# A change to a kernel

A Trainium2 kernel in raw Bass. Each change is traced through the code before it is run; then its result is given, and at the end why.

## The inputs

The reference program's inputs, by name, type and shape:

~~~text
x: float32 [3125, 256]
src: int32 [100000]
dst: int32 [100000]
edge_type_8: int32 [100000]
edge_weight: float32 [100000]
node_vec: float32 [3125]
L0_gnn_W1: float32 [256, 128]
L0_gnn_b1: float32 [128]
L0_gnn_W2: float32 [128, 64]
L0_gnn_b2: float32 [64]
L0_gnn_W3: float32 [64, 128]
L0_gnn_b3: float32 [128]
L0_gnn_W4: float32 [128, 256]
L0_gnn_b4: float32 [256]
L1_gnn_gat_w: float32 [256, 256]
L1_gnn_gat_a_src: float32 [4, 64]
L1_gnn_gat_a_tgt: float32 [4, 64]
L1_gnn_gat_b: float32 [256]
L1_gnn_ln_local_g: float32 [256]
L1_gnn_ln_local_b: float32 [256]
L1_gnn_ln_global_g: float32 [256]
L1_gnn_ln_global_b: float32 [256]
L1_gnn_ln2_g: float32 [256]
L1_gnn_ln2_b: float32 [256]
L1_gnn_in_proj_w: float32 [512, 256]
L1_gnn_conv_w: float32 [256, 4]
L1_gnn_conv_b: float32 [256]
L1_gnn_x_proj_w: float32 [48, 256]
L1_gnn_dt_proj_w: float32 [256, 16]
L1_gnn_dt_proj_b: float32 [256]
L1_gnn_A_log: float32 [256, 16]
L1_gnn_D_param: float32 [256]
L1_gnn_out_proj_w: float32 [256, 256]
L1_gnn_wl: float32 [256, 256]
L1_gnn_wg: float32 [256, 256]
L1_gnn_ff1_w: float32 [512, 256]
L1_gnn_ff1_b: float32 [512]
L1_gnn_ff2_w: float32 [256, 512]
L1_gnn_ff2_b: float32 [256]
L2_gnn_weights: float32 [3, 8, 256, 256]
L2_gnn_roots: float32 [3, 256, 256]
L2_gnn_biases: float32 [3, 256]
L3_gnn_W: float32 [256, 128]
L3_gnn_attn_l: float32 [2, 64]
L3_gnn_attn_r: float32 [2, 64]
L3_gnn_gat_bias: float32 [128]
L3_gnn_lin_W: float32 [128, 256]
L3_gnn_lin_b: float32 [256]
~~~

## The kernel

This version passes the check below. Parts that the changes do not touch are left out, as marked.

~~~python
from contextlib import ExitStack
import concourse.bass as bass
from concourse import mybir
F32, BF16, F16, I32 = mybir.dt.float32, mybir.dt.bfloat16, mybir.dt.float16, mybir.dt.int32
ALU, ACT, AX = mybir.AluOpType, mybir.ActivationFunctionType, mybir.AxisListType
P = 128
N = 3125
D = 256
T = -(-N // P)
NP = T * P
E = 100000
C = -(-E // P)
# ... lines 13 to 16 left out
REL = 8
BANK = 512
# ... lines 19 to 21 left out
J = 400
NJ = NP // J
# ... lines 24 to 29 left out
WIDE = 4 * J
# ... lines 31 to 60 left out
    def sb(self, name, shape, dt=F32):
        return self.ctx.enter_context(self.nc.sbuf_tensor(f"{self.name}_{name}", shape, dt))
# ... lines 63 to 66 left out
    def sems(self, *names):
        return [self.sem(n) for n in names]
# ... lines 69 to 103 left out
def edge_tables(nc, g, src, dst, kind):
    full = E // P
    tail = E - full * P
    R = CT - 1
    H = NG // 2
    W = CT * P
    with Phase(nc, "edge") as ph:
# ... lines 111 to 133 left out
        s_fill, s_in, s_val, s_end, s_T, s_Tc, s_st, s_row, s_v, s_io, s_sp, s_fl = ph.sems(
            "fill", "in", "val", "end", "T", "Tc", "st", "row", "v", "io", "sp", "fl")
# ... lines 136 to 176 left out
        def _(act):
            act.wait_ge(s_T, 4)
            nc.scalar.copy(g.rows[:, :], psum[2][:, 0:W])
# ... lines 180 to 256 left out
def first_target_tile(nc, g, later):
    W = CT * P
    NB = NPAIR // PER
    with Phase(nc, "own0") as ph:
# ... lines 261 to 272 left out
        acc = [ph.ps(f"acc{k}", [P, BANK]) for k in range(4)]
        flag = ph.ps("flag", [P, 1])
        s_io, s_num, s_v, s_flag, s_few, s_mine, s_hot, s_used, s_sum, s_copied = ph.sems(
            "io", "num", "v", "flag", "few", "mine", "hot", "used", "sum", "copied")
# ... lines 277 to 281 left out
        def _(dve):
# ... lines 283 to 300 left out
            def batch(n, first, before, j):
                c = step_start(nc, first + j * Q)
                slot = dve.snap((before + j) % RING)
                dve.wait_ge(s_used, before + j + 1)
# ... lines 305 to 340 left out
        def _(pe):
            nc.tensor.matmul(flag[:, :], g.ones[0:1, :], g.few[0:1, 0:1], start=True, stop=True).then_inc(s_flag, 1)
            pe.sem_inc(s_used, RING)
            pe.sem_inc(s_copied, 4)
            regs = tile_registers(pe, "pair")
            def group(n, k, first, count, before):
                bank = acc[k % 4]
                pe.wait_ge(s_copied, n + 1)
                nc.tensor.matmul(bank[:, 0:W16], g.zeros[:, 0:P], g.zeros[:, 0:W16], start=True, stop=False)
                with pe.Fori(0, count, 1) as j:
# ... lines 351 to 356 left out
                    last.then_inc(s_used, 1)
# ... lines 358 to 362 left out
        def _(act):
            act.wait_ge(s_few, 1)
            for n in range(NPAIR):
                act.wait_ge(s_sum, n + 1)
                nc.scalar.activation(counts[:, :, n * GD:(n + 1) * GD], acc[n % 4][:, 0:W16].rearrange("p (h c) -> p h c", c=GD),
# ... lines 368 to 374 left out
    before, late = (eng.snap(r) for r in counted)
# ... lines 376 to 382 left out
def adjacency(nc, g):
    with Phase(nc, "adj") as ph:
# ... lines 385 to 394 left out
        acc = [ph.ps(f"acc{k}", [P, BANK]) for k in range(4)]
# ... lines 396 to 398 left out
        s_io, s_num, s_mine, s_hot, s_used, s_sum, s_copied, s_strip, s_tp, s_miss, s_post, s_v, s_m, s_mt = ph.sems(
            "io", "num", "mine", "hot", "used", "sum", "copied", "strip", "tp", "miss", "post", "v", "m", "mt")
# ... lines 401 to 412 left out
        def _(dve):
# ... lines 414 to 419 left out
            def batch(n, first, before, j):
                c = step_start(nc, first + j * Q)
                slot = dve.snap((before + j) % RING)
                dve.wait_ge(s_used, before + j + 1)
# ... lines 424 to 444 left out
            nc.vector.tensor_reduce(most[0:1, :], acc[0][0:1, 0:P], AX.X, ALU.max).then_inc(s_v, 1)
# ... lines 446 to 455 left out
        def _(pe):
            pe.sem_inc(s_used, RING)
# ... lines 458 to 461 left out
            def group(n, k, first, count, before):
                bank = acc[k % 4]
                pe.wait_ge(s_copied, n + 1)
                nc.tensor.matmul(bank[:, 0:W16], g.zeros[:, 0:P], g.zeros[:, 0:W16], start=True, stop=False)
                with pe.Fori(0, count, 1) as j:
# ... lines 467 to 472 left out
                    last.then_inc(s_used, 1)
# ... lines 474 to 503 left out
            nc.tensor.transpose(acc[0][0:1, 0:P], most[:, :], g.ident[:, :]).then_inc(s_mt, 1)
        @block.scalar
        def _(act):
# ... lines 507 to 514 left out
            def step(t, u, i):
                after = not isinstance(t, int)
                for k in range(PER):
# ... lines 518 to 520 left out
                    nc.scalar.copy(counts[u][:, :, k * GD:(k + 1) * GD],
                                   acc[k % 4][:, 0:W16].rearrange("p (t d) -> p t d", d=GD)).then_inc(s_copied, 1)
# ... lines 523 to 528 left out
                nc.scalar.copy(strip[u][:, :, :], counts[u][:, :, :]).then_inc(s_strip, 1)
# ... lines 530 to 563 left out
def turned_weights(nc, name, g, jobs):
    blocks = []
    for n, (w, out) in enumerate(jobs):
        O, I = w.shape
# ... lines 568 to 570 left out
    with Phase(nc, name) as ph:
# ... lines 572 to 587 left out
        def _(act):
            for b, (n, o, no, k, ni) in enumerate(blocks):
                act.wait_ge(s_t, b + 1)
                nc.scalar.copy(jobs[n][1][0:ni, k // P, o:o + no], tp[b % 4][0:ni, 0:no]).then_inc(s_c, 1)
def project(nc, name, g, x, weights, width, store, scale=None, extra=None, ones_at=None):
# ... lines 593 to 595 left out
    with Phase(nc, name) as ph:
# ... lines 597 to 602 left out
        s_st = ph.pool_sems(g, 2)
# ... lines 604 to 645 left out
        def _(act):
            def step(t, i, u):
                act.wait_ge(s_tp, t + 3)
                nc.scalar.copy(turned[u][:, :, :].rearrange("p k n -> p (k n)"), tp[u][:, :]).then_inc(s_turn, 1)
# ... lines 650 to 681 left out
def aggregate(nc, name, g, F, y, out, beside=None, y_dram=None):
    U = 5
    W = 3 * F
    with Phase(nc, name) as ph:
# ... lines 686 to 689 left out
        acc = [ph.ps(f"acc{u}", [P, BANK]) for u in range(U)]
        s_in = ph.sems(*(f"in{u}" for u in range(U)))
        s_free = ph.sems(*(f"free{u}" for u in range(U)))
        s_y, s_split, s_sum, s_out, s_v = ph.sems("y", "split", "sum", "out", "v")
# ... lines 694 to 711 left out
        def _(pe):
            for u in range(U):
                pe.sem_inc(s_free[u], 1)
            pe.sem_inc(s_out, U)
            pe.wait_ge(s_split, 1)
            with pe.Fori(0, T // U, 1) as i:
                count, before = strips_of(pe, i)
                for u in range(U):
                    pe.wait_ge(s_out, i * U + (u + 1))
                    nc.tensor.matmul(acc[u][:, 0:W], g.ident16[:, :],
                                     split[:, bass.ds(i * U + u, 1), :].rearrange("p t w -> p (t w)"), start=True, stop=False)
                    with pe.Fori(0, count, 1) as q:
                        pe.wait_ge(s_in[u], (before + q) * 16 + 16)
                        for s in range(T):
                            last = nc.tensor.matmul(acc[u][:, 0:W], strip[u][:, s * P:(s + 1) * P], split[:, s, :],
                                                    start=False, stop=False)
                        last.then_inc(s_free[u], 1)
                    nc.tensor.matmul(acc[u][:, 0:W], g.zeros[:, 0:P], g.zeros[:, 0:W], start=False, stop=True).then_inc(s_sum, 1)
        @block.scalar
        def _(act):
            with act.Fori(0, T // U, 1) as i:
                for u in range(U):
                    act.wait_ge(s_sum, i * U + (u + 1))
                    nc.scalar.copy(sums[:, bass.ds(i * U + u, 1), :].rearrange("p t w -> p (t w)"),
                                   acc[u][:, 0:W]).then_inc(s_out, 1)
        @block.vector
        def _(dve):
# ... lines 739 to 747 left out
            dve.wait_ge(s_out, U + T)
# ... lines 749 to 751 left out
class Norm:
    def __init__(self, ph, name):
# ... lines 754 to 756 left out
        self.s_var, self.s_std, self.s_rec, self.s_out = ph.sems(*(f"{name}_{n}" for n in ("var", "std", "rec", "out")))
    def dve(self, nc, dve, v, x, gain=None, shift=None, before=None, done=None):
# ... lines 759 to 774 left out
        def finish(k):
            a, b = GROUPS[k]
            dve.wait_ge(self.s_out, b)
# ... lines 778 to 791 left out
    def act(self, nc, act, x, before=None):
        for k in range(len(GROUPS) + 1):
# ... lines 794 to 799 left out
            if k:
                act.wait_ge(self.s_rec, k)
                for t in range(*GROUPS[k - 1]):
                    nc.scalar.activation(x[:, t, :], x[:, t, :], ACT.Identity, bias=self.less[:, t:t + 1],
                                         scale=self.std[:, t:t + 1]).then_inc(self.s_out, 1)
# ... lines 805 to 808 left out
def load_x(nc, g, x, x_dram, later):
    with Phase(nc, "loadx") as ph:
# ... lines 811 to 816 left out
        s_z, s_in, s_st, s_v, s_d = ph.sems("z", "in", "st", "v", "d")
# ... lines 818 to 821 left out
        def _(dve):
            nc.vector.memset(buf[:, whole, :], 0.0).then_inc(s_z, 1)
# ... lines 824 to 864 left out
        def _(sp):
            sp.wait_ge(s_z, 1)
# ... lines 867 to 872 left out
def gcn_stack(nc, g, x_dram, ranking, W1, b1, W2, b2, W3, b3, W4, b4, x_out):
    F = 64
    with Phase(nc, "gcn") as top:
# ... lines 876 to 923 left out
        with Phase(nc, "gcns") as st:
            y = st.sb("y", [P, T, F + 1])
            a64 = st.sb("a64", [P, T, F])
            a65 = st.sb("a65", [P, T, F + 1])
            y64 = st.sb("y64", [P, T, F])
            for n in range(4):
# ... lines 930 to 933 left out
                aggregate(nc, f"agg{n}", g, width, yy, a, ranking.part(n), y_dram if n == 0 else None)
# ... lines 935 to 961 left out
            with Phase(nc, "gcno") as ph:
# ... lines 963 to 968 left out
                s_in, s_v, s_a, s_t, s_c, s_m, s_r, s_o, s_st = ph.sems("in", "v", "a", "t", "c", "m", "r", "o", "st")
# ... lines 970 to 995 left out
                def _(act):
                    def before(group):
                        low = GROUPS[group + 1][0] if 0 < group < len(GROUPS) - 1 else 0 if group == 0 else T
                        high = GROUPS[min(group + 1, len(GROUPS) - 1)][1]
                        for k, pr in enumerate(pairs):
                            if low <= pr[0] < high:
                                act.wait_ge(s_t, k + 1)
                                nc.scalar.copy(turned[k % 2][:, 0:len(pr) * P], tp[k % 2][:, 0:len(pr) * P]).then_inc(s_c, 1)
# ... lines 1004 to 1021 left out
class Ranking:
# ... lines 1023 to 1027 left out
        self.before = ph.sb("before", [P, NP], BF16)
# ... lines 1029 to 1033 left out
    def keys(self):
        nc, g, key = self.nc, self.g, self.key
        whole = N // P
        with Phase(nc, "rankk") as ph:
# ... lines 1038 to 1042 left out
            s_in, s_k, s_st, s_kc, s_io, s_t, s_z = ph.sems("in", "k", "st", "kc", "io", "t", "z")
# ... lines 1044 to 1048 left out
            def _(sp):
                sp.wait_ge(s_z, 1)
# ... lines 1051 to 1064 left out
            def _(dve):
                nc.vector.memset(nrow[:, :], 1e30).then_inc(s_z, 1)
# ... lines 1067 to 1073 left out
    def part(self, n):
        nc, key = self.nc, self.key
        start, end = n * T // 4, (n + 1) * T // 4
        def work(dve):
            v = Tick(self.s_v[n], dve)
            with dve.Fori(0, end - start, 1) as i:
                v.loop(i, 3)
                at = bass.ds(i + start, 1)
                v(nc.vector.tensor_scalar(self.before[:, :], self.g.numbers[:, :], self.own[:, at], None, ALU.is_lt))
                v(nc.vector.scalar_tensor_tensor(self.same[:, :], key[:, :], self.keyc[:, at], self.before[:, :],
                                                 ALU.is_equal, ALU.mult))
                v(nc.vector.scalar_tensor_tensor(self.less[:, :], key[:, :], self.keyc[:, at], self.same[:, :],
                                                 ALU.is_lt, ALU.add, accum_out=self.rank[:, at]))
# ... lines 1087 to 1090 left out
def score_rows(nc, name, g, H, extra, row_dram, col0=0):
    W = extra.shape[2]
    half = [(0, 13), (13, T)]
    with Phase(nc, name) as ph:
        rows = [ph.sb(f"rows{k}", [13 * W, P]) for k in range(2)]
        tp = [ph.ps(f"tp{k}", [13 * W, P]) for k in range(2)]
        s_t, s_c, s_st = ph.sems("t", "c", "st")
# ... lines 1098 to 1109 left out
            for k, (a, b) in enumerate(half):
                sp.wait_ge(s_c, k + 1)
                for t in range(a, b):
                    sp.dma_start(row_dram[:, t * P:(t + 1) * P], rows[k][(t - a) * W:(t - a + 1) * W, :]).then_inc(s_st, 16)
            sp.wait_ge(s_st, 16 * T)
def attention(nc, name, g, H, pr_dram, scores, agg_dram, by_target, side=None):
    with Phase(nc, name) as top:
        rows_dram = nc.dram_tensor(f"{name}_scores", (2 * H, NP), F32).ap()
        m_dram = nc.dram_tensor(f"{name}_best", (H, NP), F32).ap()
        score_rows(nc, f"{name}s", g, H, scores, rows_dram)
        top_m = top.sb("m", [P, T, H])
        top_p = top.sb("mp", [P, 1])
        with Phase(nc, f"{name}m") as ph:
            srow = ph.sb("srow", [P, H, NP])
            gone = [ph.sb(f"gone{u}", [P, NP], BF16) for u in range(2)]
            junk = ph.sb("junk", [P, H, NP], BF16)
            top4 = ph.sb("top4", [P, 2, H])
            best = ph.sb("best", [P, T, H])
            s_row, s_used, s_v, s_x = ph.sems("row", "used", "v", "x")
            s_in = ph.sems("in0", "in1")
            if side:
                side_ph = ph.ctx.enter_context(Phase(nc, f"{name}i"))
                block = ph.block()
                side.beside(side_ph, block)
            else:
                block = ph.block()
            @block.sync
            def _(sp):
                sp.dma_start(srow[:, :, :].rearrange("p h n -> p (h n)"),
                             row(rows_dram[0:H, :].rearrange("h n -> (h n)"))).then_inc(s_row, 16)
                def step(t, i, u):
                    a = sp.snap(t * P) if not isinstance(t, int) else t * P
                    need = sp.snap(t + 1) if not isinstance(t, int) else t + 1
                    sp.wait_ge(s_used, need)
                    sp.sem_inc(g.waited, 1)
                    sp.dma_start(gone[u][:, :], g.absent[bass.ds(a, P), :]).then_inc(s_in[u], 16)
                with sp.Fori(0, T // 2, 1) as i:
                    step(2 * i, i, 0)
                    step(2 * i + 1, i, 1)
                step(T - 1, T // 2, 0)
            @block.vector
            def _(dve):
                dve.wait_ge(s_row, 16)
                dve.sem_inc(s_used, 2)
                def step(t, i, u):
                    dve.wait_ge(s_in[u], (i + 1) * 16)
                    dve.sem_inc(g.waited, 1)
                    for h in range(H):
                        last = nc.vector.tensor_tensor_reduce(out=junk[:, h, :], in0=srow[:, h, :], in1=gone[u][:, :], scale=1.0,
                                                              scalar=-3e38, op0=ALU.subtract, op1=ALU.max,
                                                              accum_out=top4[:, u, h:h + 1])
                    last.then_inc(s_x, 1)
                    dve.wait_ge(s_x, t + 1)
                    nc.vector.tensor_copy(best[:, bass.ds(t, 1), :].rearrange("p a h -> p (a h)"), top4[:, u, :]).then_inc(s_used, 1)
                with dve.Fori(0, T // 2, 1) as i:
                    step(2 * i, i, 0)
                    step(2 * i + 1, i, 1)
                step(T - 1, T // 2, 0)
                v = Tick(s_v, dve)
                dve.wait_ge(s_used, T + 2)
                if by_target:
                    v(nc.vector.tensor_scalar(top_m[:, :, :], best[:, :, :], 0.5 * NEG, -NEG, ALU.is_lt, ALU.mult))
                    v(nc.vector.tensor_tensor(best[:, :, :], best[:, :, :], top_m[:, :, :], ALU.add))
                v(nc.vector.tensor_tensor(best[:, :, :], best[:, :, :], scores[:, :, H:2 * H], ALU.add))
                v(nc.vector.scalar_tensor_tensor(top_m[:, :, :], best[:, :, :], 0.2, best[:, :, :], ALU.mult, ALU.max))
                if not by_target:
                    real = N - (T - 1) * P
                    v(nc.vector.tensor_reduce(top_p[:, :], top_m[:, 0:T - 1, :], AX.XY, ALU.max))
                    v(nc.vector.tensor_reduce(top4[0:real, 0, 0:1], top_m[0:real, T - 1, :], AX.X, ALU.max))
                    v(nc.vector.tensor_tensor(top_p[0:real, :], top_p[0:real, :], top4[0:real, 0, 0:1], ALU.max))
        if by_target:
            score_rows(nc, f"{name}t", g, H, top_m, m_dram)
        U = 3
        with Phase(nc, f"{name}x") as ph:
            t1 = ph.sb("t1", [P, H, NP])
            t2 = ph.sb("t2", [P, H, NP])
            s08 = ph.sb("s08", [P, T, H])
            s02 = ph.sb("s02", [P, T, H])
            allm = ph.sb("allm", [P, 1])
            allp = ph.sb("allp", [P, P])
# ... lines 1190 to 1196 stand in the diff
            s_in = ph.sems(*(f"in{u}" for u in range(U)))
            s_z, s_e, s_w, s_used, s_out, s_st = ph.sems("z", "e", "w", "used", "out", "st")
            s_mp, s_t2 = ph.sems("mp", "t2")
            spots = [(c, at, s) for c in range(0, NP, WIDE) for at in range(0, H, 2) for s in range(T)]
            Q_ALL = len(spots)
            PARTS = Q_ALL // T
            block = ph.block()
            @block.sync
            def _(sp):
                if not by_target:
                    with nc.allow_non_contiguous_dma(reason="one number for each partition"):
                        sp.dma_start(m_dram[0:1, 0:P].rearrange("o p -> p o"), top_p[:, :]).then_inc(s_mp, 16)
                sp.dma_start(t1[:, :, :].rearrange("p h n -> p (h n)"),
                             row(rows_dram[H:2 * H, :].rearrange("h n -> (h n)"))).then_inc(s_row, 16)
                if by_target:
                    sp.dma_start(t2[:, :, :].rearrange("p h n -> p (h n)"),
                                 row(m_dram.rearrange("h n -> (h n)"))).then_inc(s_row, 16)
                else:
                    sp.wait_ge(s_mp, 16)
                    sp.dma_start(allp[:, :], row(m_dram[0:1, 0:P].rearrange("o p -> (o p)"))).then_inc(s_row, 16)
                for q, (c, at, s) in enumerate(spots):
                    u = q % U
                    if q >= U:
                        sp.wait_ge(s_used, q - U + 1)
                    sp.dma_start(adj[u][:, :], g.adj[s * P:(s + 1) * P, c:c + WIDE]).then_inc(s_in[u], 16)
                    sp.dma_start(feat[u][:, :], pr_dram[s * P:(s + 1) * P, at * 65:at * 65 + 130]).then_inc(s_in[u], 16)
            @block.vector
            def _(dve):
                v = Tick(s_v, dve)
                dve.wait_ge(s_row, 32)
                if by_target:
                    v(nc.vector.tensor_tensor(t1[:, :, :], t1[:, :, :], t2[:, :, :], ALU.subtract))
                    v(nc.vector.tensor_scalar(t2[:, :, :], t2[:, :, :], -0.8, None, ALU.mult))
                    v(nc.vector.scalar_tensor_tensor(t2[:, :, :], t1[:, :, :], 0.2, t2[:, :, :], ALU.mult, ALU.add))
                    v(nc.vector.tensor_scalar(s02[:, :, :], scores[:, :, 0:H], 0.2, None, ALU.mult))
                else:
                    v(nc.vector.tensor_reduce(allm[:, :], allp[:, :], AX.X, ALU.max))
                    v(nc.vector.tensor_scalar(t2[:, H // 2:, :], t1[:, H // 2:, :], 0.2, None, ALU.mult))
                    v(nc.vector.tensor_scalar(s02[:, :, :], scores[:, :, 0:H], 0.2, allm[:, 0:1], ALU.mult, ALU.subtract))
                v(nc.vector.tensor_scalar(s08[:, :, :], scores[:, :, 0:H], 0.8, None, ALU.mult))
                dve.sem_inc(s_ready, 1)
                if not by_target:
                    dve.wait_ge(s_t2, H // 2)
                def scores_of(q):
                    c, at, s = spots[q]
                    if q >= U:
                        dve.wait_ge(s_used, q - U + 1)
                    for h in range(2):
                        last = nc.vector.scalar_tensor_tensor(w[q % U][:, h, :], t1[:, at + h, c:c + WIDE], s08[:, s, at + h:at + h + 1],
                                                              t2[:, at + h, c:c + WIDE], ALU.add, ALU.max)
                    last.then_inc(s_z, 1)
                def weights_of(q):
                    u = q % U
                    dve.wait_ge(s_in[u], (q // U + 1) * 32)
                    dve.wait_ge(s_e, q + 1)
                    nc.vector.scalar_tensor_tensor(w[u][:, :, :], w[u][:, :, :], 1.0,
                                                   adj[u][:, :].unsqueeze(1).to_broadcast([P, 2, WIDE]),
                                                   ALU.min, ALU.mult).then_inc(s_w, 1)
                scores_of(0)
                for q in range(Q_ALL):
                    if q + 1 < Q_ALL:
                        scores_of(q + 1)
                    weights_of(q)
            @block.scalar
            def _(act):
                if not by_target:
                    act.wait_ge(s_row, 32)
                    for h in range(H // 2):
                        nc.scalar.activation(t2[:, h, :], t1[:, h, :], ACT.Copy, scale=0.2).then_inc(s_t2, 1)
                act.wait_ge(s_ready, 1)
                def exponents(q):
                    c, at, s = spots[q]
                    act.wait_ge(s_z, q + 1)
                    for h in range(2):
                        last = nc.scalar.activation(w[q % U][:, h, :], w[q % U][:, h, :], ACT.Exp, bias=s02[:, s, at + h:at + h + 1])
                    last.then_inc(s_e, 1)
                def end(n):
# ... lines 1274 to 1286 stand in the diff
                        end(q // T - 1)
                end(PARTS - 1)
                act.wait_ge(s_st, 2 * PARTS * 16)
            @block.tensor
            def _(pe):
                for q, (c, at, s) in enumerate(spots):
                    u, n = q % U, q // T
                    if s == 0 and n:
                        pe.wait_ge(s_out, 2 * n)
                    pe.wait_ge(s_in[u], (q // U + 1) * 32)
                    pe.wait_ge(s_w, q + 1)
                    for h in range(2):
                        for b in range(NB):
                            last = nc.tensor.matmul(acc[h][b][:, :], feat[u][:, h * 65:(h + 1) * 65], w[u][:, h, b * J:(b + 1) * J],
                                                    start=s == 0, stop=s == T - 1)
                    last.then_inc(s_used, 1)
def heads_to_nodes(nc, name, g, H, agg_dram, out, floor):
    with Phase(nc, name) as ph:
        part = [ph.sb(f"part{u}", [65, H, P]) for u in range(2)]
        den = ph.sb("den", [P, H])
        tp = [ph.ps(f"tp{u}", [P, BANK]) for u in range(2)]
        s_in = ph.sems("in0", "in1")
        s_t, s_o, s_v = ph.sems("t", "o", "v")
        block = ph.block()
        def turns(eng, step):
            with eng.Fori(0, T // 2, 1) as i:
                step(2 * i, i, 0)
                step(2 * i + 1, i, 1)
            step(T - 1, T // 2, 0)
        @block.sync
        def _(sp):
            def step(t, i, u):
                a = sp.snap(t * P) if not isinstance(t, int) else t * P
                need = sp.snap(t + 1) if not isinstance(t, int) else t + 1
                sp.wait_ge(s_t, need)
                sp.sem_inc(g.waited, 1)
                sp.dma_start(part[u][:, :, :], agg_dram[:, :, bass.ds(a, P)].rearrange("h c n -> c h n")).then_inc(s_in[u], 16)
            turns(sp, step)
        @block.tensor
        def _(pe):
            pe.sem_inc(s_t, 2)
            def step(t, i, u):
                pe.wait_ge(s_in[u], (i + 1) * 16)
                pe.wait_ge(s_o, t)
                for h in range(H):
                    last = nc.tensor.transpose(tp[u][:, h * 65:(h + 1) * 65], part[u][:, h, :], g.ident[0:65, 0:65])
                last.then_inc(s_t, 1)
            turns(pe, step)
        @block.vector
        def _(dve):
            def step(t, i, u):
                dve.wait_ge(s_t, t + 3)
                heads = tp[u][:, 0:H * 65].rearrange("p (h c) -> p h c", c=65)
                nc.vector.tensor_scalar(den[:, :].unsqueeze(2), heads[:, :, 64:65], floor[1], None, floor[0]).then_inc(s_v, 1)
                dve.wait_ge(s_v, 2 * t + 1)
                nc.vector.reciprocal(den[:, :], den[:, :]).then_inc(s_v, 1)
                dve.wait_ge(s_v, 2 * t + 2)
                nc.vector.tensor_tensor(out[:, bass.ds(t, 1), :].rearrange("p a (h c) -> p (a h) c", c=64), heads[:, :, 0:64],
                                        den[:, :].unsqueeze(2).to_broadcast([P, H, 64]), ALU.mult).then_inc(s_o, 1)
            turns(dve, step)
def score_weights(nc, name, g, W, turned, a_src, a_tgt, H, out):
    K = H * 64 // P
    with Phase(nc, name) as ph:
        diag = ph.sb("diag", [P, K, 2 * H])
        mm = ph.ps("mm", [P, 2 * 2 * H])
        s_z, s_in, s_m = ph.sems("z", "in", "m")
        block = ph.block()
        @block.vector
        def _(dve):
            nc.vector.memset(diag[:, :, :], 0.0).then_inc(s_z, 1)
            dve.wait_ge(s_m, 1)
            nc.vector.tensor_copy(out[:, :, H * 64:H * 66], mm[:, :].rearrange("p (k c) -> p k c", k=2))
        @block.sync
        def _(sp):
            sp.wait_ge(s_z, 1)
            for n, a in enumerate((a_src, a_tgt)):
                for h in range(H):
                    p = 64 * (h % 2)
                    with nc.allow_non_contiguous_dma(reason="64 numbers"):
                        sp.dma_start(diag[p:p + 64, h // 2, n * H + h:n * H + h + 1],
                                     a[h, :].rearrange("(c o) -> c o", o=1)).then_inc(s_in, 16)
        @block.tensor
        def _(pe):
            pe.wait_ge(s_in, 2 * H * 16)
            for k in range(2):
                for o in range(K):
# ... lines 1373 to 1375 left out
class SortedInput:
# ... lines 1377 to 1379 left out
    def beside(self, ph, block):
# ... lines 1381 to 1424 left out
        def _(act):
            for t in range(T):
                act.wait_ge(s_t, t + 1)
                nc.scalar.copy(xsT[:, :, t * P:(t + 1) * P], tp[t % 2][:, :].rearrange("p (k n) -> p k n", k=2)).then_inc(s_c, 1)
# ... lines 1429 to 1434 left out
def local_branch(nc, g, x_dram, gat_w, a_src, a_tgt, gat_b, gain, shift, hl_dram, in_w, raw_dram, z_dram):
    H = 4
    pr_dram = nc.dram_tensor("local_rows", (NP, H * 65 + 2 * H), F32).ap()
    agg_dram = nc.dram_tensor("local_agg", (H, 65, NP), F32).ap()
    with Phase(nc, "loc") as top:
# ... lines 1440 to 1449 left out
        attention(nc, "gat", g, H, pr_dram, scores, agg_dram, False,
                  SortedInput(nc, g, x_dram, inT, raw_dram, z_dram))
        with Phase(nc, "loco") as ph:
# ... lines 1453 to 1457 left out
            heads_to_nodes(nc, "loch", g, H, agg_dram, h, (ALU.add, 1e-16))
            s_in, s_row, s_v, s_a, s_e, s_o, s_st = ph.sems("in", "row", "v", "a", "e", "o", "st")
# ... lines 1460 to 1473 left out
            def _(dve):
# ... lines 1475 to 1482 left out
                def before(k, a, b):
                    dve.wait_ge(s_e, k + 1)
# ... lines 1485 to 1488 left out
            def _(act):
                for k, (a, b) in enumerate(GROUPS):
                    act.wait_ge(s_a, k + 1)
                    nc.scalar.activation(w[:, a:b, :], w[:, a:b, :], ACT.Exp).then_inc(s_e, 1)
# ... lines 1493 to 1503 left out
def moved_rows(nc, name, g, table, buf, scatter):
    with Phase(nc, name) as ph:
# ... lines 1506 to 1508 left out
        def _(pool):
            for t in range(T):
                at = bass.IndirectOffsetOnAxis(ap=g.rank[:, t:t + 1], axis=0)
                if scatter:
                    pool.indirect_dma_start(table, at, buf[:, t, :], None).then_inc(s_m, 16)
                else:
                    pool.indirect_dma_start(buf[:, t, :], None, table, at).then_inc(s_m, 16)
# ... lines 1516 to 1534 left out
def mamba(nc, g, raw_dram, z_dram, conv_w, conv_b, x_w, dt_w, dt_b, A_log, D_par, out_w, ym_dram):
    S, R, K = 16, 16, 4
    dbc_dram = nc.dram_tensor("dbc", (R + 2 * S, NP), F32).ap()
    xc_dram = nc.dram_tensor("conv_x", (2, P, NP), F32).ap()
    with Phase(nc, "mam") as top:
# ... lines 1540 to 1553 left out
        with Phase(nc, "mama") as ph:
# ... lines 1555 to 1582 left out
            with Phase(nc, "mamad") as pp:
                dbc = pp.sb("dbc", [R + 2 * S, NP])
                s_st = pp.sem("st")
                with Phase(nc, "mamae") as pq:
                    s_st = pq.sem("st")
                    block = pq.block()
                    banked_products(nc, pq, "mamae", block,
                                    [(R + 2 * S, [(xT[:, k, :], xsT[:, k, :]) for k in range(2)])],
                                    lambda n, a, b, psum: nc.scalar.copy(dbc[:, a:b], psum))
# ... lines 1592 to 1595 left out
                with Phase(nc, "mamag") as pq:
                    s_st = pq.sem("st")
# ... lines 1598 to 1624 left out
        with Phase(nc, "mamb") as mid:
            yT = mid.sb("yT", [P, 2, NP])
            for ct in range(2):
                with Phase(nc, f"mamb{ct}") as ph:
# ... lines 1629 to 1632 left out
                    st = [ph.sb(f"st{k}", [P, NP]) for k in range(2)]
                    hs = ph.sb("hs", [P, NP])
                    acc = ph.ps("acc", [P, NP])
# ... lines 1636 to 1639 left out
                    def _(sp):
                        for q in range(2 * S):
# ... lines 1642 to 1646 left out
                            at = R + (q % 2) * S + q // 2
                            sp.dma_start(bc[q % RING3][:, :],
                                         row(dbc_dram[at:at + 1, :].rearrange("o n -> (o n)"))).then_inc(s_bc[q % RING3], 16)
                    @block.scalar
                    def _(act):
# ... lines 1652 to 1656 left out
                        for a, b in BANKS:
                            nc.scalar.copy(yT[:, ct, a:b], acc[:, a:b])
                    @block.vector
                    def _(dve):
                        for s in range(S):
# ... lines 1662 to 1665 left out
                            nc.vector.tensor_tensor(st[k][:, :], u[:, ct, :], bc[B % RING3][:, :], ALU.mult).then_inc(s_x, 1)
                            dve.wait_ge(s_x, s + 1)
                            dve.wait_ge(s_dA, s + 1)
                            nc.vector.tensor_tensor_scan(hs[:, :], dA[:, :], st[k][:, :], 0.0, ALU.mult, ALU.add).then_inc(s_h, 1)
                            dve.wait_ge(s_h, s + 1)
                            dve.wait_ge(s_bc[C % RING3], 16 * (C // RING3 + 1))
                            nc.vector.tensor_tensor(st[k][:, :], hs[:, :], bc[C % RING3][:, :], ALU.mult).then_inc(s_hc, 1)
                    @block.tensor
                    def _(pe):
                        for a, b in BANKS:
                            nc.tensor.matmul(acc[:, a:b], g.zeros[:, 0:P], g.zeros[:, 0:b - a], start=True, stop=False)
                        for s in range(S):
                            pe.wait_ge(s_hc, s + 1)
                            for a, b in BANKS:
                                last = nc.tensor.matmul(acc[:, a:b], ident[:, :], st[s % 2][:, a:b], start=False, stop=s == S - 1)
                            last.then_inc(s_y, 1)
            with Phase(nc, "mamo") as ph:
# ... lines 1683 to 1687 left out
                s_in, s_v, s_r, s_m, s_e, s_st = ph.sems("in", "v", "r", "m", "e", "st")
# ... lines 1689 to 1691 left out
                def _(sp):
                    sp.dma_start(xc[:, :, :], xc_dram.rearrange("k p n -> p k n")).then_inc(s_in, 16)
                    sp.dma_start(z[:, :, :], z_dram.rearrange("k p n -> p k n")).then_inc(s_in, 16)
                    sp.wait_ge(s_e, len(pairs))
# ... lines 1696 to 1706 left out
                def _(pe):
                    pe.wait_ge(s_r, 1)
                    for q, pr in enumerate(pairs):
                        if q > 1:
                            pe.wait_ge(s_e, q - 1)
# ... lines 1712 to 1717 left out
                def _(act):
                    for q, pr in enumerate(pairs):
                        act.wait_ge(s_m, q + 1)
                        nc.scalar.copy(outv[:, pr[0]:pr[-1] + 1, :].rearrange("p t d -> p (t d)"), mm[q % 2][:, 0:len(pr) * D]).then_inc(s_e, 1)
def mixed_branches(nc, g, x_dram, hl_dram, ym_dram, gg, gb, wl, wg, f1w, f1b, f2w, f2b, ng, nb, x_out):
    ha_dram = nc.dram_tensor("h_attn", (NP, D), F32).ap()
    s_dram = nc.dram_tensor("h_and_ff", (NP, D), F32).ap()
    with Phase(nc, "mixa") as ph:
# ... lines 1726 to 1730 left out
        s_in, s_row, s_v, s_o, s_st = ph.sems("in", "row", "v", "o", "st")
# ... lines 1732 to 1755 left out
    with Phase(nc, "mixb") as top:
# ... lines 1757 to 1764 left out
        with Phase(nc, "mixc") as ph:
# ... lines 1766 to 1849 left out
            def _(act):
                def turned_in(t):
                    act.wait_ge(s_t, t + 1)
                    nc.scalar.copy(bothT[:, :, :].rearrange("p c n -> p (c n)"), tp[:, :]).then_inc(s_tc, 1)
# ... lines 1854 to 1857 left out
                def mixed_in(t):
                    act.wait_ge(s_q, t + 1)
                    nc.scalar.copy(hT[:, :, :].rearrange("p c n -> p (c n)"), tq[:, :]).then_inc(s_qc, 1)
# ... lines 1861 to 1912 left out
def residual_norm(nc, name, x_dram, h_dram, x_out, gain=None, shift=None):
    with Phase(nc, name) as ph:
# ... lines 1915 to 1919 left out
        s_in, s_row, s_v, s_o, s_st = ph.sems("in", "row", "v", "o", "st")
# ... lines 1921 to 1984 left out
def gather_sum(nc, name, g, table, own, near, out=None, then=None):
    B, R = G_SUM, SLOTS
    WIDE = (REL + 1) * D
    NC = REL // 2
    with Phase(nc, name) as ph:
        rows = ph.sb("rows", [P, R, B, PIECES * D], BF16)
        at = ph.sb("at", [P, R * B], I32)
# ... lines 1992 to 1994 left out
        acc = [ph.ps(f"acc{u}", [P, BANK]) for u in range(2)]
        s_in = ph.pool_sems(g, R)
        s_landed, s_at, s_lane, s_hot, s_free, s_seen, s_sum, s_part, s_res = ph.sems(
            "landed", "at", "lane", "hot", "free", "seen", "sum", "part", "res")
        s_st = ph.sems("st0", "st1")
        if then:
            load_weights, next_bias, next_table = then
            w = ph.sb("w", [P, 2, WIDE])
# ... lines 2003 to 2011 left out
            s_w, s_tp, s_turn, s_root, s_own, s_mm, s_hi, s_rest, s_mid, s_low = ph.sems(
# ... lines 2013 to 2020 left out
        def _(sp):
            if then:
                for to, a in load_weights(w):
                    sp.dma_start(to, a).then_inc(s_w, 16)
# ... lines 2025 to 2031 left out
        def _(pool):
            turns = turns_of(pool, g)
            with pool.Fori(0, turns, 1) as i:
                for u in range(R):
# ... lines 2036 to 2038 left out
                    for k in range(B):
                        n = u * B + k
                        pool.indirect_dma_start(rows[:, u, k, :], None, table,
                                                bass.IndirectOffsetOnAxis(ap=at[:, n:n + 1], axis=0)).then_inc(s_in[u], 16)
        @block.vector
        def _(dve):
            dve.sem_inc(s_res, 1)
            def ask(batch, chunk):
# ... lines 2047 to 2049 left out
                nc.vector.tensor_copy(at[:, bass.ds(dve.snap(slot * B), B)], g.rows[:, bass.ds(c, B)]).then_inc(s_at, 1)
# ... lines 2051 to 2111 left out
            with dve.Fori(1, T // 2, 1) as i:
                step(2 * i, 0, i - 1, AHEAD, AHEAD, acc[1])
                step(2 * i + 1, 1, i, AHEAD, AHEAD, acc[0])
            step(T - 1, 0, T // 2 - 1, AHEAD, None, acc[1])
            evict(T - 1, 0, T // 2, acc[0])
# ... lines 2117 to 2119 left out
        def _(pe):
# ... lines 2121 to 2171 left out
            def step(t, u, i):
# ... lines 2173 to 2175 left out
                add(before + (t - 1), pe.snap((before + (R - 1)) % R), acc[u], start=True)
                with pe.Fori(0, late, 1) as j:
                    gathered(before + j, before + t + j, acc[u])
                if then:
                    if i is None:
                        pe.wait_ge(s_w, (REL + 1) * 16)
# ... lines 2182 to 2184 left out
                with pe.Fori(0, AHEAD, 1) as j:
                    gathered(before + late + j, before + t + late + j, acc[u])
                end(acc[u])
# ... lines 2188 to 2197 left out
        def _(act):
# ... lines 2199 to 2202 left out
            def step(t, u, i):
# ... lines 2204 to 2217 left out
                for n in range(NC):
                    act.wait_ge(s_mm, t * NC + (n + 1))
                    nc.scalar.copy(prod[u][:, pair(n), 0, :], product(n)).then_inc(s_hi, 1)
                for n in range(NC):
                    act.wait_ge(s_rest, t * NC + (n + 1 + NC))
                    nc.scalar.copy(prod[u][:, pair(n), 1, :], rest[n][:, :, :]).then_inc(s_mid, 1)
# ... lines 2224 to 2235 left out
def last_attention(nc, g, x_dram, W, a_l, a_r, bias, lin_w, lin_b, out):
# ... lines 2237 to 2239 left out
    agg_dram = nc.dram_tensor("last_agg", (H, 65, NP), F32).ap()
    h_dram = nc.dram_tensor("last_h", (NP, D), F32).ap()
    with Phase(nc, "las") as top:
# ... lines 2243 to 2251 left out
        attention(nc, "lat", g, H, pr_dram, scores, agg_dram, True)
        with Phase(nc, "laso") as ph:
# ... lines 2254 to 2259 left out
            heads_to_nodes(nc, "lash", g, H, agg_dram, h, (ALU.max, 1e-30))
            tp = [ph.ps(f"tp{u}", [P, BANK]) for u in range(2)]
            mm = [ph.ps(f"mm{u}", [P, BANK]) for u in range(2)]
            s_in, s_v, s_a, s_t, s_c, s_m, s_r, s_o, s_st = ph.sems("in", "v", "a", "t", "c", "m", "r", "o", "st")
# ... lines 2264 to 2289 left out
            def _(act):
                for k, pr in enumerate(pairs):
                    act.wait_ge(s_t, k + 1)
                    nc.scalar.copy(turned[k % 2][:, 0:len(pr) * P], tp[k % 2][:, 0:len(pr) * P]).then_inc(s_c, 1)
# ... lines 2294 to 2321 left out
        first, count, before = eng.snap(loaded[3 * k]), eng.snap(loaded[3 * k + 1]), eng.snap(counted[k])
# ... lines 2323 to 2330 left out
        to = part[:, :, r]
        nc.tensor.matmul(near[:, :], to, prod[:, r, 0:2, :].rearrange("p k d -> p (k d)"),
                         start=isinstance(t, int) and t == 0 and r == 0, stop=False)
        last = nc.tensor.matmul(near[:, D:2 * D], to, prod[:, r, 2, :], start=False, stop=False)
# ... lines 2335 to 2337 left out
def first_table(nc, name, g, x_dram, w, bias, own, table, near):
    NC = REL // 2
    with Phase(nc, name) as ph:
# ... lines 2341 to 2414 left out
        def _(act):
            def turned_in(t, u):
                act.wait_ge(s_tp, t + 3)
                nc.scalar.copy(turned[u][:, :, :].rearrange("p k n -> p (k n)"), tp[u][:, :]).then_inc(s_turn, 1)
            def step(t, i, u):
# ... lines 2420 to 2425 left out
                for n in range(NC):
                    act.wait_ge(s_mm, t * NC + (n + 1))
                    nc.scalar.copy(prod[u][:, pair(n), 0, :], product(n)).then_inc(s_hi, 1)
                for n in range(NC):
                    act.wait_ge(s_rest, t * NC + (n + 1 + NC))
                    nc.scalar.copy(prod[u][:, pair(n), 1, :], rest[n][:, :, :]).then_inc(s_mid, 1)
# ... lines 2432 to 2463 left out
    loaded, (before, late) = regs
# ... lines 2465 to 2467 left out
def program(nc, x, src, dst, kind, noise, gcn, local, ssm, mix, rel, last, out):
    ctx = ExitStack()
    with ctx:
        g = Shared()
        def sb(name, shape, dt=F32):
            return ctx.enter_context(nc.sbuf_tensor(f"g_{name}", shape, dt))
        def dram(name, shape, dt=F32):
            return nc.dram_tensor(name, shape, dt).ap()
# ... lines 2476 to 2563 left out
~~~

## The check

Each version is built for the chip and then run in the instruction-level simulator with its race detector on. The run must end, and the outputs must be finite and agree with the reference within bounds. A version can fail by a data race, a semaphore race, a deadlock, NaN or inf, wrong values, a read of memory that it has not written, or a refusal by the build. The simulator fills memory that was never written with NaN and refuses most reads of bytes that still belong to an earlier tile.

## Change 1, to the kernel above

~~~diff
--- before.py
+++ after.py
@@ -1190,7 +1190,7 @@
             adj = [ph.sb(f"adj{u}", [P, WIDE]) for u in range(U)]
             feat = [ph.sb(f"feat{u}", [P, 2 * 65]) for u in range(U)]
             w = [ph.sb(f"w{u}", [P, 2, WIDE]) for u in range(U)]
-            agg = ph.sb("agg", [65, WIDE])
+            agg = [ph.sb(f"agg{h}", [65, WIDE]) for h in range(2)]
             NB = WIDE // J
             acc = [[ph.ps(f"acc{h}{b}", [65, J]) for b in range(NB)] for h in range(2)]
             s_row, s_v, s_ready = ph.sems("row", "v", "ready")
@@ -1274,13 +1274,13 @@
                     c, at, _ = spots[n * T]
                     act.wait_ge(s_used, (n + 1) * T)
                     for h in range(2):
-                        if n or h:
-                            act.wait_ge(s_st, (2 * n + h) * 16)
+                        if n:
+                            act.wait_ge(s_st, (2 * n - 1 + h) * 16)
                         for b in range(NB):
-                            last = nc.scalar.copy(agg[:, b * J:(b + 1) * J], acc[h][b][:, :])
+                            last = nc.scalar.copy(agg[h][:, b * J:(b + 1) * J], acc[h][b][:, :])
                         last.then_inc(s_out, 1)
                         act.wait_ge(s_out, 2 * n + h + 1)
-                        act.dma_start(agg_dram[at + h, :, c:c + WIDE], agg[:, :]).then_inc(s_st, 16)
+                        act.dma_start(agg_dram[at + h, :, c:c + WIDE], agg[h][:, :]).then_inc(s_st, 16)
                 for q in range(Q_ALL):
                     exponents(q)
                     if q and q % T == 0:
~~~

### Trace

1. The hunks in order.
 - Hunk 1 (line 1193): `agg` goes from one `[65, WIDE]` fp32 SBUF tensor to a list of two, `agg[0]` and `agg[1]`.
 - Hunk 2a (line 1277): the wait on `s_st` moves from `if n or h` at `(2 * n + h) * 16` to `if n` at `(2 * n - 1 + h) * 16`.
 - Hunk 2b: the ScalarE copy writes `agg[h]`, and the DMA issued from ACT reads `agg[h]`. Banks `acc[h][b]`, semaphore `s_out` and the final `s_st` wait are unchanged.

2. Space. With NP = 3200 and WIDE = 1600, one `agg` is 1600 * 4 = 6400 bytes per partition, so growth is 6400. The phase with H = 4 (as `local_branch` sets it) holds `t1` and `t2` at 51200 each, `w` 38400, `adj` 19200, `feat` 1560, `agg` now 12800, `s08` and `s02` 800, `allp` 512, `allm` 4: 175676 bytes. The usable figure is about 212992. Tensors of `g` and the outer phases are partly left out, so the full total cannot be formed; the growth alone shows no refusal.

3. Operands. `nc.scalar.copy(agg[h][:, b * J:(b + 1) * J], acc[h][b][:, :])` is PSUM `[65, 400]` fp32 into SBUF `[65, 400]` fp32, legal for ScalarE. Four blocks of 400 fill all 1600 columns before the DMA. Is the DMA ordered after all four? `last.then_inc(s_out, 1)` is on the fourth copy, and `act.wait_ge(s_out, 2 * n + h + 1)` precedes `act.dma_start`. ScalarE is a strict FIFO, so the read of `agg[h]` follows its writes. This closes.

4. PSUM release. PE waits `s_out >= 2 * n` at the first spot of part n. Part n - 1 gives increments 2n - 1 and 2n after each half's copies, so the count 2n means both halves are evacuated. The buffer split does not change it. This closes.

5. Loop counts. `spots` has 2 * 2 * 25 = 100 entries, so PARTS = 4 and `end` runs for n = 0..3, issuing eight DMAs, D0..D7. D(2n + h) reads `agg[h]`. `act.wait_ge(s_st, 2 * PARTS * 16)` asks for 128, the sum of all eight; the final wait is complete and no wait asks more than can arrive. No deadlock.

6. First trip, n = 0. Neither half waits on `s_st`. Copy to `agg[0]`, D0 issued; copy to `agg[1]`, D1 issued. Different buffers, so no overlap. However, D0 and D1 are now both in flight, each with `.then_inc(s_st, 16)` on the same semaphore. In the old code h = 1 waited 16, so only one store was ever outstanding.

7. Second trip, n = 1, h = 0. The wait is `(2 * 1 - 1 + 0) * 16 = 16`, meant to say that D0 has finished reading `agg[0]`. Which increments can meet it? D0 and D1 together supply 32, and no wait has seen either complete. D1 alone can supply 16, or parts of D0 and D1 can add to 16. Does the shared ACT queue order them? The Trainium skill's DMA page says completion is not FIFO per issuing engine, and that two in-flight DMAs sharing one semaphore can fill a count before the earlier one has fully landed. So 16 does not identify D0.

8. Does another wait close it? `act.wait_ge(s_used, (n + 1) * T)` counts PE matmuls, and `s_z`, `s_e`, `s_w` count compute; none of these depends on D0. The `s_out` wait counts ScalarE copies. The time spent on the 25 spots of a part makes D0 likely done, but it is not an ordering. Nothing closes it.

9. Middle and last trips. n = 1, h = 1 waits 32 for D1, with D2 also issued: three stores supply 48, so D0 and D2 can meet it without D1. n = 3, h = 0 waits 80 with D0..D5 issued, 96 in all; h = 1 waits 96 with D0..D6 issued. Every such wait is one store short of what was issued, so the ambiguity recurs at each.

10. Consequence for bytes. If the wait is met by D1, the copy for n = 1, h = 0 overwrites `agg[0]` while D0 may still read it: a data race behind the same fault. The DRAM destinations `agg_dram[at + h, :, c:c + WIDE]` are disjoint across the eight stores. The other in-flight buffers shown in this phase use `s_in[u]` with a full multiple of 32 before reuse, so they do not share the weakness.

11. Weighing. Shapes, space growth, PSUM handover and final count show no fault. The first fault met is the wait for 16 at n = 1, h = 0, which D0's and D1's increments can both meet. It exists on every schedule. The forecast is a semaphore race on `s_st`, with the data race on `agg[0]` as the second candidate.

Verdict before the run: it fails with a semaphore race (chance of passing: 8 in 100).

### Result

The version failed with a semaphore race.

~~~text
SemaphoreRace: Activation (I-9681) waits for semaphore $229 gatx_st >= 16, which can be met by Activation (I-9597) (incremented it to 16) and also by Activation (I-9603) (incremented it to 32): on hardware the wait may pass after either.
~~~

## Trying a fix

Step 7 found this: Activation (I-9681) waits for gatx_st >= 16 at n = 1, h = 0, while I-9597 and I-9603, likely D0 and D1, both increment $229. The repair gives each `agg[h]` its own count, which serves step 9's waits too.

~~~diff
--- before.py
+++ after.py
@@ -1196,5 +1196,6 @@
             s_row, s_v, s_ready = ph.sems("row", "v", "ready")
             s_in = ph.sems(*(f"in{u}" for u in range(U)))
-            s_z, s_e, s_w, s_used, s_out, s_st = ph.sems("z", "e", "w", "used", "out", "st")
+            s_z, s_e, s_w, s_used, s_out = ph.sems("z", "e", "w", "used", "out")
+            s_st = ph.sems("st0", "st1")
             s_mp, s_t2 = ph.sems("mp", "t2")
             spots = [(c, at, s) for c in range(0, NP, WIDE) for at in range(0, H, 2) for s in range(T)]
@@ -1276,10 +1277,10 @@
                     for h in range(2):
                         if n:
-                            act.wait_ge(s_st, (2 * n - 1 + h) * 16)
+                            act.wait_ge(s_st[h], n * 16)
                         for b in range(NB):
                             last = nc.scalar.copy(agg[h][:, b * J:(b + 1) * J], acc[h][b][:, :])
                         last.then_inc(s_out, 1)
                         act.wait_ge(s_out, 2 * n + h + 1)
-                        act.dma_start(agg_dram[at + h, :, c:c + WIDE], agg[h][:, :]).then_inc(s_st, 16)
+                        act.dma_start(agg_dram[at + h, :, c:c + WIDE], agg[h][:, :]).then_inc(s_st[h], 16)
                 for q in range(Q_ALL):
                     exponents(q)
@@ -1287,5 +1288,6 @@
                         end(q // T - 1)
                 end(PARTS - 1)
-                act.wait_ge(s_st, 2 * PARTS * 16)
+                for h in range(2):
+                    act.wait_ge(s_st[h], PARTS * 16)
             @block.tensor
             def _(pe):
~~~

Before part n copies into `agg[h]`, exactly n stores have been issued on `s_st[h]`, so `n * 16` needs all of them and the next increment is ordered after the wait. This also closes the overwrite of `agg[0]`. With PARTS = 4 each final wait asks for 64, which four stores supply. The phase takes one more semaphore; the left-out allocation could run short, but that is a small risk. SBUF and PSUM totals stay as in the failing version. Chance of passing: 94 in 100.

The patched version passed the check.

The run confirms that separate counts clear the semaphore race and that the extra semaphore fits; it does not show the patched version on a chip, where it was not run. The patch cures the fault and keeps two buffers and two stores in flight, giving up one more semaphore. "PARTS = 4" and 64 hold for `local_branch` with `H = 4`; the `H` of `last_attention` is left out. No other printed place needs mending.

## Why change 1 failed

The deciding rule is on the Trainium skill's page "DMA: Bandwidth & Descriptors": completion is not FIFO per issuing engine, and two DMAs in flight on one semaphore can fill a count early. Before the change, `(2 * n + h) * 16` asked for every increment issued so far. On a chip the copy could overwrite `agg[0]` under a running store (not run); the 25 spots between make that unlikely, not excluded.

The trace in hindsight. The forecast was right. Step 7 decided it, with step 6 showing two stores outstanding. Recounted for `H` = 4: 100 spots, 4 parts, eight stores; at `n` = 3 the waits are 80 with 96 issued and 96 with 112 issued. The phase sum of 175676 bytes also recounts. Step 2 left the full space total open because lines are left out; the patched version keeps both `agg` tensors and passed, which settles it. Steps 7, 9 and 10 go too far where they let a later store meet a wait without the earlier one. The stores have one shape and all come from ACT, so they use the same engines, and within one ring D1's increment comes after D0's read; its strongly ordered increment also lands after D0's writes on that engine. D1 therefore cannot supply all 16 before D0 has finished. The danger is the mixture that step 7 also names: increments of both stores from the engines that are ahead add up to 16 while another engine still reads D0's bytes in `agg[0]`. The same holds for D0, D1 and D2 in step 9.

To carry over. When one staging buffer becomes two and the wait is relaxed by one store, check whether the stores still share a semaphore: a wait for fewer increments than were issued cannot tell which DMA finished, unless the increments it leaves out are ordered after the ones it counts.
